# A change to a kernel

A Trainium2 kernel in raw Bass. Each change is traced through the code before it is run; then its result is given, and at the end why.

## The kernel

This version passes the check below. Parts that the changes do not touch are left out, as marked.

~~~python
import numpy as np
import concourse.bass as bass
from concourse import mybir
import itertools
from contextlib import ExitStack
def layer_kernel(nc, x, Wq, Wdkv, Wuk, Wuv, ln_g, ln_b, Wo_h, Wo, bo,
                 gate_w, gate_b, expert_w, expert_b, out):
    f32, f16, u32, i32 = mybir.dt.float32, mybir.dt.float16, mybir.dt.uint32, mybir.dt.int32
    ALU, ACT, AX = mybir.AluOpType, mybir.ActivationFunctionType, mybir.AxisListType.X
    ds = bass.ds
    B, S, E = x.shape
    H, L, HD = Wdkv.shape
    NE = gate_w.shape[1]
    P = 128
    KB = E // P
    HK = P // HD
    CH = 512
    CT = CH // P
    NC = S // CH
    ST = S // P
    BH = B * H
    V1 = HD + 1
    SCALE = 1.0 / float(L) ** 0.5
    WS = 256.0
    TOP = 2
    NT = B * ST
    HPB = P // HD
    PT = -(-(NT * TOP + NE - 1) // 2) * 2
    MS = 64.0
    AHEAD_G = 4
    LOWEST = -3.0e38
    FAR = 32768.0
    EPS = 1e-5
    q_dram = nc.dram_tensor("q_pieces", (2, BH * HD, S), f16, kind="Internal").ap()
    k_dram = nc.dram_tensor("k_pieces", (2, BH * HD, S), f16, kind="Internal").ap()
    v_dram = nc.dram_tensor("v_rows", (BH, P, ST, V1), f32, kind="Internal").ap()
    xn_dram = nc.dram_tensor("xn_rows", (NT * P, 2 * E), f16, kind="Internal").ap()
    id_dram = nc.dram_tensor("token_of_place", (P * PT, 1), u32, kind="Internal").ap()
    den_dram = nc.dram_tensor("denominators", (BH, 2, S), f32, kind="Internal").ap()
    inv_dram = nc.dram_tensor("inverses", (BH, S), f32, kind="Internal").ap()
    row_dram = nc.dram_tensor("maxima_rows", (BH, NC, S // NC), f16, kind="Internal").ap()
    comb_dram = nc.dram_tensor("output_pieces", (P, 2 * KB * E), f16, kind="Internal").ap()
    y_dram = nc.dram_tensor("expert_rows", (PT * P, E), f32, kind="Internal").ap()
    ctx = ExitStack()
    with ctx:
        def sb(name, shape, dt):
            return ctx.enter_context(nc.sbuf_tensor(name, shape, dt))
        def sem(name):
            return ctx.enter_context(nc.semaphore(name))
# ... lines 50 to 64 left out
        deny = sb("deny", [P, P], f16)
        later = sb("later", [P, P], f16)
# ... lines 67 to 112 left out
        logits = tR(NT * NE).rearrange("p (g e) -> p g e", e=NE)
        from_end = tR(NE)
        tA = carve(arena1)
        x_in = [tA(CT * E).rearrange("p (t c) -> p t c", t=CT) for _ in range(2)]
# ... lines 117 to 133 left out
        q_st = [tB(S, f16) for _ in range(2)]
        k_st = [tB(S, f16) for _ in range(2)]
        v_sb = [tB(ST * V1).rearrange("p (j f) -> p j f", j=ST) for _ in range(2)]
        ot = [tB(CH) for _ in range(2)]
        PMS = NC
        TR = 32
        pm = sb("pm", [P, NC, CT, PMS], f32)
        mx = sb("mx", [P, NC, CT], f32)
        mx16 = sb("mx16", [P, NC, TR], f16)
        mxT = sb("mxT", [P, NC, TR], f16)
# ... lines 144 to 162 left out
        OUT_RING = 8
# ... lines 164 to 172 left out
        PS = ctx.enter_context(nc.psum_tensor("PS", [P, 8, CH], f32))
        OUT_SEMS = [f"{name}{q}" for name in ("xc_in", "out_done", "yg_in") for q in range(OUT_RING)]
# ... lines 175 to 187 left out
        def linker(engine, semaphore, base=0):
            n = [0]
            def link(ins):
                n[0] += 1
                ins.then_inc(semaphore, 1)
                engine.wait_ge(semaphore, count(base + n[0]))
            return link, n
        START = 4
        FROM_ZERO = ["id_zero", "id_done", "ids_in", "xg_in0", "xg_in1", "xg_in2", "xg_in3"] + OUT_SEMS[-OUT_RING:]
        def count(n):
            return n + START
        def start(engine, part):
            for semaphore in [s[name] for name in s if name not in FROM_ZERO][part::5]:
                engine.sem_inc(semaphore, START)
        def wait_stored(engine):
            for h in range(2):
                engine.wait_ge(s[f"q_out{h}"], count(16 * 2 * B * NC))
                engine.wait_ge(s[f"k_out{h}"], count(16 * 2 * B * NC))
                engine.wait_ge(s[f"x_out{h}"], count(16 * B * NC))
                engine.wait_ge(s[f"v_out{h}"], count(16 * NC))
        block = ctx.enter_context(nc.Block())
        x_v = x.rearrange("b (g p) d -> b p g d", p=P)
        q_v = q_dram.rearrange("z (b k r) s -> z b r k s", b=B, k=KB)
        k_v = k_dram.rearrange("z (b k r) s -> z b r k s", b=B, k=KB)
        v_v = v_dram.rearrange("(b h) r j f -> b r h (j f)", b=B)
        xn_v = xn_dram.rearrange("(b g p) d -> b p g d", b=B, p=P)
# ... lines 214 to 220 left out
        PER_IT = B * CT
        def ahead_tile(i, p, o, more):
            q = p + o
            if q < 0 or (q >= PER_IT and not more):
                return None
            ii = i + q // PER_IT
            q %= PER_IT
            return ii * PER_IT + q, q // CT, q % CT, ii
        def run_tiles(engine, step):
            for p in range(-ROWS_AHEAD, 0):
                step(0, p, True)
            with engine.Fori(0, NC - 1) as i:
                for p in range(PER_IT):
                    step(i, p, True)
            for p in range(PER_IT):
                step(NC - 1, p, False)
        QUERIES_AHEAD, TURN_AHEAD, ROWS_AHEAD = 2, 3, 4
# ... lines 238 to 249 left out
        UNITS = head_units()
        NU = len(UNITS)
        LAST = {max(k for k, un in enumerate(UNITS) if un[0] == c): c for c in range(NC)}
        FIRST = {min(k for k, un in enumerate(UNITS) if un[0] == c): c for c in range(NC)}
        PIECES = [(i, p, min(CH, P * (i + 1) - CH * p)) for i in range(ST) for p in range(i // CT + 1)]
        NP_ = len(PIECES)
        FIRST_ROWS, BESIDE = 16, 3
        PV_LAG, ROW_LAG, BOUNCE_LAG, LOAD_FROM = 2, 1, 2, 1
        S1_FROM = 6
        MOVE_LAG, DEN_LAG, ADD_LAG, REC_LAG, INV_LAG, BACK_LAG = (PV_LAG + d for d in (1, 3, 5, 6, 7, 9))
        MUL_LAG, HI_LAG, LO_LAG, KEEP_LAG = (PV_LAG + d for d in (11, 14, 15, 17))
        HEAD_END = NU - 1
        OT_OUT = 16 * 3 * NC // 2
        SPLIT = (13, 14, 15)
        LEAD = range(KEEP_LAG + 1)
        SPAN = range(KEEP_LAG + 1, 2 * NU + KEEP_LAG + 1)
        SPAN4 = range(KEEP_LAG + 1, HPB * NU + KEEP_LAG + 1)
        assert KEEP_LAG < NU
        DIAG = {k: d for d, k in enumerate(k for k, un in enumerate(UNITS) if un[4])}
        ND = len(DIAG)
# ... lines 270 to 272 left out
        EXPS_TO = [sum(len(parts(q)) for q in range(k + 1)) for k in range(NU)]
        NX = EXPS_TO[-1]
        S2_RING, S1_RING = 3, 3
# ... lines 276 to 279 left out
        def s2_bank(k, x):
            return 3 + (EXPS_TO[k] - len(parts(k)) + x) % S2_RING
        S1_BANK = [n % S1_RING for n in range(NP_ - 1)] + [1]
        S1_BACK = [min(d for d in range(1, NP_) if S1_BANK[n - d] == S1_BANK[n]) for n in range(NP_)]
        COLS = [0]
        for un in UNITS:
            COLS.append(COLS[-1] + sum(un[2]))
        BY_SLOT = [NP_ * cols // COLS[-1] for cols in COLS]
        EARLY = NP_ - BY_SLOT[S1_FROM]
        def slot_pieces(k):
            return [divmod(n + EARLY, NP_) for n in range(BY_SLOT[k], BY_SLOT[k + 1])]
        MARKED, ROUTED, ROUTING_ITS = 12, 35 + NE + 1, 2
        COUNT_SLOT = 16
        CHUNK_END = {max(n for n, pc in enumerate(PIECES) if pc[0] // CT == c): c for c in range(NC)}
        @block.sync
        def _(sp):
            start(sp, 0)
# ... lines 297 to 303 left out
                sp.dma_start(bdo[r, :, r], Wo_h.rearrange("(k j) e d -> j e k d", j=HK)[j]).then_inc(s["wqo_in"], 16)
            for u in range(B):
                for h in range(2):
                    sp.dma_start(x_in[u][:, 2 * h:2 * h + 2], x_v[u][:, 2 * h:2 * h + 2, :]).then_inc(s[f"x_in{u}{h}"], 16)
            def step(i, p, more, last=False):
                at = ahead_tile(i, p, ROWS_AHEAD - 1, more)
                if at and at[2] % 2 and more and not (last and at[0] % PER_IT < p):
                    n, u, tl, ii = at
                    h = tl // 2
                    sp.wait_ge(s["xn_done"], count(n + 1))
                    sp.dma_start(x_in[u][:, 2 * h:2 * h + 2], x_v[u][:, ds((ii + 1) * CT + 2 * h, 2), :]
                                 ).then_inc(s[f"x_in{u}{h}"], 16)
                at = ahead_tile(i, p, 0, more)
                if at and at[2] % 2:
                    n, u, tl, ii = at
                    h = tl // 2
                    sp.wait_ge(s["kl_done"], count(n + 1))
                    for z, a in enumerate((k_hi, k_lo)):
                        sp.dma_start(k_v[z][u][:, :, ds(ii * CH + h * 2 * P, 2 * P)],
                                     a[:, :, h * 2 * P:(h + 1) * 2 * P]).then_inc(s[f"k_out{h}"], 16)
                    if tl == CT - 1:
                        sp.wait_ge(s["v_done"], count(n + 1))
                        sp.dma_start(v_v[u][:, :, ds(ii * (CT * V1), CT * V1)],
                                     v_st[u].rearrange("p h t f -> p h (t f)")).then_inc(s[f"v_out{u}"], 16)
                at = ahead_tile(i, p, ROWS_AHEAD, more)
                if at and at[2] % 2:
                    n, u, tl, ii = at
                    h = tl // 2
                    sp.wait_ge(s["xl_done"], count(n + 1))
                    sp.dma_start(xn_v[u][:, ds(ii * CT + h * 2, 2), :],
                                 x16[:, h * 2:h * 2 + 2].rearrange("p t z c -> p t (z c)")).then_inc(s[f"x_out{h}"], 16)
                at = ahead_tile(i, p, QUERIES_AHEAD, more)
                if at and at[2] % 2:
                    n, u, tl, ii = at
                    h = tl // 2
                    sp.wait_ge(s["ql_done"], count(n + 1))
                    for z, a in enumerate((q_hi, q_lo)):
                        sp.dma_start(q_v[z][u][:, :, ds(ii * CH + h * 2 * P, 2 * P)],
                                     a[:, :, h * 2 * P:(h + 1) * 2 * P]).then_inc(s[f"q_out{h}"], 16)
            for p in range(-ROWS_AHEAD, 0):
                step(0, p, True)
            with sp.Fori(0, NC - 2) as i:
                for p in range(PER_IT):
                    step(i, p, True)
            for p in range(PER_IT):
                step(NC - 2, p, True, last=True)
            def first_head(u):
                for z in range(2):
                    sp.wait_ge(s[f"q_out{z}"], count(32 * (B * NC - 1)))
                    sp.wait_ge(s[f"k_out{z}"], count(32 * (B * NC - 1)))
                sp.wait_ge(s["v_out0"], count(16 * NC))
                sp.wait_ge(s["b_zero"], count(1))
                for n in range(3):
                    sp.dma_start(q_st[u][HD * n:HD * (n + 1), :], q_dram[n // 2][u * HD:(u + 1) * HD, :]).then_inc(s[f"ld{u}"], 16)
                    sp.dma_start(k_st[u][HD * n:HD * (n + 1), :], k_dram[n % 2][u * HD:(u + 1) * HD, :]).then_inc(s[f"ld{u}"], 16)
                sp.dma_start(v_sb[u], v_dram[u]).then_inc(s[f"lv{u}"], 16)
            for p in range(PER_IT):
                step(NC - 1, p, False)
                if p == PER_IT - 2:
                    first_head(0)
            first_head(1)
            def max_row(sh, w, c):
                sp.wait_ge(s["mx_done"], count(sh * NC + c + 1))
                sp.sem_inc(s["step_at"], 1)
                sp.dma_start(row_dram[ds(sh, 1), c].rearrange("o (r b i) -> (o b) r i", r=CT, i=TR), mxT[0:P:TR // CT, c, :]
                             ).then_inc(s[f"row_out{c}"], 16)
            def row_back(sh, w, c):
                sp.wait_ge(s[f"row_out{c}"], count((sh + 1) * 16))
                sp.sem_inc(s["step_at"], 1)
                sp.dma_start(q_st[w][3 * HD:3 * HD + 1, c * CH:(c + 1) * CH], row_dram[ds(sh, 1), c]).then_inc(s[f"row_in{c}"], 16)
            def ot_moves(hd, u, c):
                o = ot[c % 2]
# ... lines 376 to 384 left out
            def heads(j, more, span):
                for kk in span:
                    w, k = divmod(kk, NU)
                    hd, u = j * HPB + w, w % 2
                    hk = kk - BOUNCE_LAG
                    if 0 <= hk and (hk < HPB * NU or more):
                        for ahead, n in slot_pieces(hk % NU):
                            if n in CHUNK_END and (hk // NU + ahead < HPB or more):
                                w, c = hk // NU + ahead, CHUNK_END[n]
                                row_back(j * HPB + w, w % 2, c)
                    hk = kk - ROW_LAG
                    if 0 <= hk and (hk < HPB * NU or more):
                        for ahead, n in slot_pieces(hk % NU):
                            if n in CHUNK_END and (hk // NU + ahead < HPB or more):
                                max_row(j * HPB + hk // NU + ahead, (hk // NU + ahead) % 2, CHUNK_END[n])
                    w = kk // NU
                    hk = kk - MOVE_LAG
                    if 0 <= hk and (hk < HPB * NU or more) and hk % NU in LAST:
                        ot_moves(j * HPB + hk // NU, hk // NU % 2, LAST[hk % NU])
                    hk = kk - DEN_LAG
                    if 0 <= hk and hk % NU == HEAD_END:
                        hd = j * HPB + hk // NU
                        for par in range(2):
                            sp.wait_ge(s[f"ot_out{par}"], count((hd + 1) * OT_OUT))
                            sp.sem_inc(s["step_at"], 1)
                        sp.wait_ge(s["rden_done"], count(hd))
                        sp.sem_inc(s["step_at"], 1)
                        sp.dma_start(den[:], den_dram[ds(hd, 1)].rearrange("o a (p f) -> p (o a) f", p=P)).then_inc(s["den_in"], 16)
                    hk = kk - INV_LAG
                    if 0 <= hk and hk % NU == HEAD_END:
                        hd = j * HPB + hk // NU
                        sp.wait_ge(s["rden_done"], count(hd + 1))
                        sp.sem_inc(s["step_at"], 1)
                        sp.dma_start(inv_dram[ds(hd, 1)].rearrange("o (p f) -> (o p) f", p=P), rden[:]).then_inc(s["inv_out"], 16)
                    hk = kk - BACK_LAG
                    if 0 <= hk and hk % NU == HEAD_END:
                        hd = j * HPB + hk // NU
                        sp.wait_ge(s["inv_out"], count((hd + 1) * 16))
                        sp.sem_inc(s["step_at"], 1)
                        sp.wait_ge(s["o_lo_done"], count(hd))
                        sp.sem_inc(s["step_at"], 1)
                        sp.dma_start(inv, inv_dram[ds(hd, 1)].to_broadcast([HD, S])
                                     ).then_inc(s["inv_in"], 16)
                    hk = kk - KEEP_LAG
                    if 0 <= hk and hk % NU == HEAD_END and (hk // NU < HPB - 1 or more):
                        keep(j, hk // NU)
# ... lines 431 to 451 left out
            def expert_rows(i):
                for u in range(2):
                    sp.wait_ge(s["y_done"], count(i * 2 + u + 1))
                    sp.dma_start(y_dram[ds((i * 2 + u) * P, P), :], y_sb[u]).then_inc(s[f"y_st{u}"], 16)
            for i in range(BESIDE + 2):
                expert_rows(i)
# ... lines 458 to 476 left out
        def _(pool):
# ... lines 478 to 512 left out
            g.tensor_scalar(from_end, iota[:, 0:NE], -1.0, float(NE), ALU.mult, ALU.add).then_inc(s["b_zero"], 1)
            def step(i, p, more):
                at = ahead_tile(i, p, ROWS_AHEAD, more)
                if at:
                    n, u, tl, ii = at
                    pool.wait_ge(s["xh_done"], count(n + 1))
                    g.tensor_tensor(x16[:, tl, 1], xn[:, tl], x16[:, tl, 0], ALU.subtract).then_inc(s["xl_done"], 1)
                at = ahead_tile(i, p, QUERIES_AHEAD, more)
                if at:
                    n, u, tl, ii = at
                    pool.wait_ge(s["rs_done"], count(n + 1))
                    pool.wait_ge(s["tr2_ps"], count(n - 1))
                    g.tensor_tensor(xr[tl % 2].rearrange("p (h d) -> p h d", h=H), xn[:, tl, :].rearrange("p (h d) -> p h d", h=H),
                                    rs[tl % 2][:].unsqueeze(2).to_broadcast([P, H, HD]), ALU.mult).then_inc(s["xr_done"], 1)
# ... lines 527 to 575 left out
            FREE = [kk for kk in SPAN if kk % NU not in DIAG and kk % NU not in SPLIT
                    and (kk - ADD_LAG) % NU != HEAD_END and (kk - LO_LAG) % NU != HEAD_END]
            IDS_IN = ROUTING_ITS - (-TOP * NT // len(FREE))
            def heads(it, more, span, ids_from):
                for kk in span:
                    if (kk < 2 * NU or more) and kk % NU in SPLIT:
                        split(it, kk)
                    if (kk < 2 * NU or more) and kk % NU in DIAG:
                        mask(it, kk)
                    hk = kk - ADD_LAG
                    if 0 <= hk and hk % NU == HEAD_END and (hk // NU < 1 or more):
                        add_halves(it * 2 + hk // NU, hk // NU)
                    hk = kk - LO_LAG
                    if 0 <= hk and hk % NU == HEAD_END and (hk // NU < 1 or more):
                        low_part(it * 2 + hk // NU)
                    if kk == NU + FIRST_ROWS and not more:
                        pool.wait_ge(s["ids_in"], 16)
                        pool.wait_ge(s["stage_free"], count(BH))
                        gather(0, 0)
                    if ids_from is not None and kk in FREE and ids_from + FREE.index(kk) < TOP * NT:
                        write_id(ids_from + FREE.index(kk))
# ... lines 597 to 629 left out
        def _(act):
# ... lines 631 to 648 left out
            def step(i, p, more):
                at = ahead_tile(i, p, 0, more)
                if at:
                    n, u, tl, ii = at
                    act.wait_ge(s["tr2_ps"], count(n + 1))
                    act.wait_ge(s["vv_ps"], count(n - 1))
                    a.activation(xrT[tl % 2].rearrange("p k c -> p (k c)"), PS[:, 4, :], ACT.Copy).then_inc(s["xrt_done"], 1)
                at = ahead_tile(i, p, ROWS_AHEAD, more)
                if at:
                    n, u, tl, ii = at
                    act.wait_ge(s["xn_done"], count(n + 1))
                    act.wait_ge(s["tp_ps"], count(n - CT + 1))
                    act.wait_ge(s[f"x_out{tl // 2}"], count((ii * B + u) * 16))
                    a.activation(x16[:, tl, 0], xn[:, tl], ACT.Copy).then_inc(s["xh_done"], 1)
                at = ahead_tile(i, p, QUERIES_AHEAD, more)
                if at:
                    n, u, tl, ii = at
                    act.wait_ge(s["q_ps"], count(n + 1))
                    act.wait_ge(s[f"q_out{tl // 2}"], count((ii * B + u) * 32))
                    a.activation(q_hi[:, :, tl * P:(tl + 1) * P], PS[:, 1, :].rearrange("p (k c) -> p k c", k=KB), ACT.Copy,
                                 scale=1.0 / WS).then_inc(s["qh_done"], 1)
                at = ahead_tile(i, p, TURN_AHEAD, more)
                if at:
                    n, u, tl, ii = at
                    act.wait_ge(s["tp_ps"], count(n + 1))
                    act.wait_ge(s["g_ps"], count(n - 1))
                    a.activation(xT[tl % 2].rearrange("p z k c -> p (z k c)"), PS[:, 2:4, :].rearrange("p z c -> p (z c)"),
                                 ACT.Copy).then_inc(s["xt_done"], 1)
                at = ahead_tile(i, p, QUERIES_AHEAD, more)
                if at:
                    n, u, tl, ii = at
                    act.wait_ge(s["var_done"], count(n + 1))
                    act.wait_ge(s["rs_done"], count(n - 1))
                    a.activation(sd[tl % 2][:], var[tl % 2][:], ACT.Sqrt, bias=eps[:], scale=1.0 / WS).then_inc(s["sd_done"], 1)
                at = ahead_tile(i, p, 0, more)
                if at:
                    n, u, tl, ii = at
                    act.wait_ge(s["k_ps"], count(n + 1))
                    act.wait_ge(s[f"k_out{tl // 2}"], count((ii * B + u) * 32))
                    a.activation(k_hi[:, :, tl * P:(tl + 1) * P], PS[:, 5, :].rearrange("p (k c) -> p k c", k=KB),
                                 ACT.Copy).then_inc(s["kh_done"], 1)
                    act.wait_ge(s["vv_ps"], count(n + 1))
                    act.wait_ge(s[f"v_out{u}"], count(ii * 16))
                    a.activation(v_st[u][:, :, tl, 0:HD], PS[:, 6, :].rearrange("p (h d) -> p h d", h=H),
                                 ACT.Copy).then_inc(s["v_done"], 1)
                at = ahead_tile(i, p, ROWS_AHEAD + 1, more)
                if at and at[2] == 0:
                    spread(at[3] * B + at[1], at[1])
# ... lines 697 to 726 left out
            def heads(it, more, span):
                for kk in span:
                    hk = kk - HI_LAG
                    if 0 <= hk and hk % NU == HEAD_END and (hk // NU < 1 or more):
                        high_part(it * 2 + hk // NU)
                    if kk < 2 * NU or more:
                        k = kk % NU
                        act.wait_ge(s["pv_done"], count(it * (2 * NU) + kk - 3))
                        for x, (a_, w) in enumerate(parts(k)):
                            act.wait_ge(s["s2_ps"], count(exps(it, kk) - len(parts(k)) + x + 1))
                            a.activation(probs[kk % 4][:, a_ * CH:a_ * CH + w], PS[:, s2_bank(k, x), 0:w], ACT.Exp,
                                         scale=SCALE).then_inc(s["exp_done"], 1)
                    pk = kk - PV_LAG
                    if kk < 2 * NU or more:
                        loads(it, kk, more)
                    if 0 <= pk and (pk < 2 * NU or more) and pk % NU in LAST:
                        q = (pk // NU) * NC + LAST[pk % NU]
                        act.wait_ge(s["pv_done"], count(it * (2 * NU) + pk + 1))
                        act.wait_ge(s[f"ot_out{q % 2}"], count((it * NC + q // 2) * (16 * 3)))
                        a.activation(ot[q % 2][0:2 * HD + V1, :], PS[0:2 * HD + V1, 6 + q % 2, :], ACT.Copy).then_inc(s["ot_done"], 1)
            heads(0, True, LEAD)
            with act.Fori(0, BH // 2 - 1) as it:
# ... lines 749 to 762 left out
        def _(dve):
# ... lines 764 to 766 left out
            def means(u, ii, tiles):
                for t in tiles:
                    if t % 2 == 0:
                        dve.wait_ge(s[f"x_in{u}{t // 2}"], count((ii + 1) * 16))
                    v.bn_stats(stats[:, t, :], x_in[u][:, t, :])
                if CT - 1 not in tiles:
# ... lines 773 to 779 left out
            def per_head(t):
                return t.rearrange("p (h d) -> p h d", h=H)
# ... lines 782 to 808 left out
            link(v.tensor_tensor(gwuk, bdo.rearrange("p k c -> p (k c)"), bv_bc[:], ALU.mult))
            v.reduce_sum(bo_c, gwuk.rearrange("p (k c) -> p k c", k=KB), AX).then_inc(s["boc_done"], 1)
            link(v.tensor_scalar(bdq, bdq, WS, None, ALU.mult))
            v.tensor_copy(bdg_hl[:, 0], bdg)
# ... lines 813 to 818 left out
            v.scalar_tensor_tensor(out=bo_bc[:], in0=PS[:, 2, :], scalar=1.0 / TOP, in1=bo_bc[:],
                                   op0=ALU.mult, op1=ALU.add).then_inc(s["bob_done"], 1)
            for k in range(KB):
                dve.wait_ge(s["comb_hi"], count(k + 1))
                v.scalar_tensor_tensor(out=comb_hl[:, 1, k, :], in0=PS[:, 4 + k, :], scalar=WS, in1=comb_hl[:, 0, k, :],
                                       op0=ALU.mult, op1=ALU.subtract).then_inc(s["comb_done"], 1)
            dve.wait_ge(s["consts"], count(1))
            for u in range(2):
                last = v.memset(v_st[u][:, :, :, HD:V1], 1.0)
            link(last)
            def step(i, p, more):
                at = ahead_tile(i, p, ROWS_AHEAD, more)
                if at and at[2] == 0:
                    n, u, tl, ii = at
                    lnk, cnt = linker(dve, s["dve_rows"], ii * B + u)
                    dve.wait_ge(s["sd4_done"], count(ii * B + u + 1))
                    lnk(v.reciprocal(rs4[:, u, :], sd4[:]))
                if at:
                    n, u, tl, ii = at
                    dve.wait_ge(s["xr_done"], count(n - CT + 1))
                    v.tensor_scalar(xn[:, tl, :], x_in[u][:, tl, :], mv[:, u, tl, 0:1], rs4[:, u, tl:tl + 1],
                                    ALU.subtract, ALU.mult).then_inc(s["xn_done"], 1)
                at = ahead_tile(i, p, QUERIES_AHEAD, more)
                if at:
                    n, u, tl, ii = at
                    dve.wait_ge(s["y_ps"], count(n + 1))
                    dve.wait_ge(s["sd_done"], count(n - 1))
                    v.tensor_tensor(prod, PS[:, 0, :], xn[:, tl, :], ALU.mult).then_inc(s["prod_done"], 1)
                at = ahead_tile(i, p, QUERIES_AHEAD, more)
                if at:
                    n, u, tl, ii = at
                    dve.wait_ge(s["prod_done"], count(n + 1))
                    v.reduce_sum(var[tl % 2][:], prod.rearrange("p (h d) -> p h d", h=H), AX).then_inc(s["var_done"], 1)
                    dve.wait_ge(s["qh_done"], count(n + 1))
                    v.scalar_tensor_tensor(out=q_lo[:, :, tl * P:(tl + 1) * P], in0=PS[:, 1, :].rearrange("p (k c) -> p k c", k=KB),
                                           scalar=1.0 / WS, in1=q_hi[:, :, tl * P:(tl + 1) * P],
                                           op0=ALU.mult, op1=ALU.subtract).then_inc(s["ql_done"], 1)
                at = ahead_tile(i, p, ROWS_AHEAD + 4, more)
                if at and at[2] < CT - 1:
                    means(at[1], at[3], (at[2],) if at[2] < CT - 2 else (CT - 2, CT - 1))
                at = ahead_tile(i, p, QUERIES_AHEAD, more)
                if at:
                    n, u, tl, ii = at
                    dve.wait_ge(s["sd_done"], count(n + 1))
                    dve.wait_ge(s["xr_done"], count(n - 1))
                    v.reciprocal(rs[tl % 2][:], sd[tl % 2][:]).then_inc(s["rs_done"], 1)
                at = ahead_tile(i, p, 0, more)
                if at:
                    n, u, tl, ii = at
                    dve.wait_ge(s["kh_done"], count(n + 1))
                    c = slice(tl * P, (tl + 1) * P)
                    v.tensor_tensor(k_lo[:, :, c], PS[:, 5, :].rearrange("p (k c) -> p k c", k=KB), k_hi[:, :, c],
                                    ALU.subtract).then_inc(s["kl_done"], 1)
                at = ahead_tile(i, p, QUERIES_AHEAD, more)
                if at and at[2] == CT - 1:
                    mine = logits[:, ds(ii * CT + u * ST, CT), :]
                    dve.wait_ge(s["g_ps"], count(n + 1))
                    G = PS[:, 7, 0:CT * 2 * NE].rearrange("p (t z e) -> p t z e", t=CT, z=2)
                    v.scalar_tensor_tensor(out=mine, in0=G[:, :, 0, :], scalar=1.0 / WS,
                                           in1=gb_bc[:].unsqueeze(1).to_broadcast([P, CT, NE]),
                                           op0=ALU.mult, op1=ALU.add).then_inc(s["dve_gates"], 1)
                    dve.wait_ge(s["dve_gates"], count(ii * B + u + 1))
                    v.scalar_tensor_tensor(out=mine, in0=G[:, :, 1, :], scalar=1.0 / WS, in1=mine,
                                           op0=ALU.mult, op1=ALU.add).then_inc(s["lg_done"], 1)
            run_tiles(dve, step)
            def routing(n):
# ... lines 885 to 956 left out
                else:
                    last = v.tensor_scalar(expert_of[:], r_exp, float(NE - 1), None, ALU.min)
                last.then_inc(s["routed"], 1)
            dve.wait_ge(s["b_zero"], count(1))
            def piece(sh, n):
                i, p, w = PIECES[n]
                c, r = divmod(i, CT)
                dve.wait_ge(s["s1_ps"], count(sh * NP_ + n + 1))
                v.reduce_max(pm[:, c, r, p:p + 1], PS[:, S1_BANK[n], 0:w], AX).then_inc(s["s1_done"], 1)
                if n in CHUNK_END:
                    lnk, cnt = linker(dve, s["dveM"], (sh * NC + c) * 2)
                    dve.wait_ge(s["s1_done"], count(sh * NP_ + n + 1))
                    lnk(v.reduce_max(mx[:, c, :], pm[:, c, :, :], AX))
                    lnk(v.tensor_scalar(mx16[:, c, 0:TR:TR // CT], mx[:, c, :], 1.0 / MS, None, ALU.mult))
                    dve.wait_ge(s[f"row_in{c}"], count(sh * 16))
                    v.transpose(mxT[:, c, :], mx16[:, c, :]).then_inc(s["mx_done"], 1)
            def invert(hd):
                lnk, cnt = linker(dve, s["dveN"], hd)
                dve.wait_ge(s["den_in"], count((hd + 1) * 16))
                dve.wait_ge(s["inv_out"], count(hd * 16))
                lnk(v.tensor_tensor(den[:, 0], den[:, 0], den[:, 1], ALU.add))
                v.reciprocal(rden[:], den[:, 0]).then_inc(s["rden_done"], 1)
            def scale(hd, u):
                dve.wait_ge(s["inv_in"], count((hd + 1) * 16))
                dve.wait_ge(s["sum_done"], count(hd + 1))
                v.tensor_tensor(inv, inv, pair[u][:, 0], ALU.mult).then_inc(s["mul_done"], 1)
            def heads(it, more, span):
                for kk in span:
                    if kk < 2 * NU or more:
                        u, k = divmod(kk, NU)
                        for ahead, n in slot_pieces(k):
                            if u + ahead < 2 or more:
                                piece(it * 2 + u + ahead, n)
                    hk = kk - REC_LAG
                    if 0 <= hk and hk % NU == HEAD_END:
                        invert(it * 2 + hk // NU)
                    hk = kk - MUL_LAG
                    if 0 <= hk and hk % NU == HEAD_END and (hk // NU < 1 or more):
                        scale(it * 2 + hk // NU, hk // NU)
            for n in range(EARLY):
                piece(0, n)
            for kk in LEAD:
                heads(0, True, [kk])
# ... lines 1000 to 1015 left out
            def rows(i):
                for u in range(2):
# ... lines 1018 to 1021 left out
                    v.scalar_tensor_tensor(out=y_sb[u], in0=PS[:, u, :], scalar=1.0 / (WS * TOP),
                                           in1=eb_bc[:, ds(e, 1), :].rearrange("p e c -> p (e c)"),
                                           op0=ALU.mult, op1=ALU.add).then_inc(s["half_done"], 1)
                    dve.wait_ge(s["half_done"], count(n + 1))
                    v.scalar_tensor_tensor(out=y_sb[u], in0=y_sb[u], scalar=0.0, in1=bo_bc[:],
# ... lines 1027 to 1046 left out
        def _(pe):
# ... lines 1048 to 1078 left out
            pe.wait_ge(s["comb_done"], count(KB))
            pe.wait_ge(s["gates_done"], count(1))
            pe.wait_ge(s["bd_done"], count(1))
            def step(i, p, more):
                at = ahead_tile(i, p, 0, more)
                if at:
                    n, u, tl, ii = at
                    pe.wait_ge(s["xr_done"], count(n + 1))
                    pe.wait_ge(s["xrt_done"], count(n))
                    for k in range(KB):
                        last = t.transpose(PS[:, 4, k * P:(k + 1) * P], xr[tl % 2][:, k * P:(k + 1) * P], ident[:])
                    last.then_inc(s["tr2_ps"], 1)
                at = ahead_tile(i, p, QUERIES_AHEAD, more)
                if at:
                    n, u, tl, ii = at
                    pe.wait_ge(s["xt_done"], count(n + 1))
                    pe.wait_ge(s["prod_done"], count(n))
                    x_ = xT[tl % 2]
                    pairs = ((0, 0), (1, 0), (0, 1))
                    for k in range(KB):
                        for q, (z, w) in enumerate(pairs):
                            last = t.matmul(PS[:, 0, k * P:(k + 1) * P], x_[:, z, k, :], bdg_hl[:, w, k, :],
                                            start=q == 0, stop=q == len(pairs) - 1)
                    last.then_inc(s["y_ps"], 1)
                    pe.wait_ge(s["ql_done"], count(n))
                    for k in range(KB):
                        for q, (z, w) in enumerate(pairs):
                            last = t.matmul(PS[:, 1, k * P:(k + 1) * P], bdq_hl[:, w, k, :], x_[:, z, k, :],
                                            start=q == 0, stop=q == len(pairs) - 1)
                    last.then_inc(s["q_ps"], 1)
                    if tl == 0:
                        pe.wait_ge(s["lg_done"], count(ii * B + u))
                    for k in range(KB):
                        for z in range(2):
                            last = t.matmul(PS[:, 7, tl * 2 * NE:(tl + 1) * 2 * NE], x_[:, z, k, :],
                                            gw_hl[:, k].rearrange("p y e -> p (y e)"),
                                            start=(k, z) == (0, 0), stop=(k, z) == (KB - 1, 1))
                    last.then_inc(s["g_ps"], 1)
                at = ahead_tile(i, p, TURN_AHEAD, more)
                if at:
                    n, u, tl, ii = at
                    pe.wait_ge(s["xl_done"], count(n + 1))
                    pe.wait_ge(s["xt_done"], count(n))
                    for z in range(2):
                        for k in range(KB):
                            last = t.matmul(PS[:, 2 + z, k * P:(k + 1) * P], x16[:, tl, z, k * P:(k + 1) * P], ident16[:],
                                            start=True, stop=True)
                    last.then_inc(s["tp_ps"], 1)
                at = ahead_tile(i, p, 0, more)
                if at:
                    n, u, tl, ii = at
                    pe.wait_ge(s["kl_done"], count(n))
                    R_ = P - P // KB + 2
                    t.matmul(PS[:, 5, :], bk_rows[0:R_, :], bk_pick[0:R_, :], start=True, stop=False)
                    pe.wait_ge(s["xrt_done"], count(n + 1))
                    for k in range(KB):
                        last = t.matmul(PS[:, 5, k * P:(k + 1) * P], bdk[:, k, :], xrT[tl % 2][:, k, :], start=False, stop=k == KB - 1)
                    last.then_inc(s["k_ps"], 1)
                    pe.wait_ge(s["v_done"], count(n))
                    for k in range(KB):
                        last = t.matmul(PS[:, 6, k * P:(k + 1) * P], xrT[tl % 2][:, k, :], bdv[:, k, :], start=True, stop=True)
                    last.then_inc(s["vv_ps"], 1)
            run_tiles(pe, step)
            pe.wait_ge(s["b_zero"], count(1))
            pe.wait_ge(s["prod_done"], count(NT))
            pe.wait_ge(s["ql_done"], count(NT))
            pe.wait_ge(s["xt_done"], count(NT))
            pe.wait_ge(s["xrt_done"], count(NT))
            def halves(bank, cols, lhsT, rhs, start, stop):
                for h in range(0, P, P // 2):
                    last = t.matmul(PS[h:h + P // 2, bank, cols], lhsT[:, h:h + P // 2], rhs, start=start, stop=stop)
                return last
            def piece(sh, w, n, first):
                i, p, wd = PIECES[n]
                if not (first and n < S1_RING):
                    pe.wait_ge(s["s1_done"], count(sh * NP_ + n + 1 - S1_BACK[n]))
                diag = p == i // CT
                last = halves(S1_BANK[n], slice(0, wd), q_st[w][0:3 * HD, i * P:(i + 1) * P], k_st[w][0:3 * HD, p * CH:p * CH + wd],
                              True, not diag)
                if diag:
                    last = halves(S1_BANK[n], slice(wd - P, wd), deny[:], later[:], False, True)
                last.then_inc(s["s1_ps"], 1)
            def heads(it, more, span):
                for kk in span:
                    u, k = divmod(kk, NU)
                    beside = []
                    if kk < 2 * NU or more:
                        c, j, wds, off, _m = UNITS[k]
                        if k in FIRST:
                            pe.wait_ge(s[f"row_in{c}"], count((it * 2 + u + 1) * 16))
                        beside = [(ahead, n) for ahead, n in slot_pieces(k) if u + ahead < 2 or more]
                        if k == S1_FROM and beside:
                            pe.wait_ge(s[f"ld{(u + 1) % 2}"], count((it + 1 + (u + 1) // 2) * LOADS))
                        lone = len(parts(k)) == 1
                        for a in range(2):
                            x = 0 if lone else a
                            if a == x:
                                pe.wait_ge(s["exp_done"], count(exps(it, kk) - len(parts(k)) + x + 1 - S2_RING))
                            at = a * off if lone else 0
                            last = halves(s2_bank(k, x), slice(at, at + wds[a]), k_st[u % 2][0:3 * HD + 1, (j + a) * P:(j + a + 1) * P],
                                          q_st[u % 2][0:3 * HD + 1, (c + 1) * CH - wds[a]:(c + 1) * CH], True, True)
                            if a == 1 or not lone:
                                last.then_inc(s["s2_ps"], 1)
                            if a == 0 and beside:
                                ahead, n = beside[0]
                                piece(it * 2 + u + ahead, (u + ahead) % 2, n, False)
                    pk = kk - PV_LAG
                    if 0 <= pk and (pk < 2 * NU or more):
                        pu, p_ = divmod(pk, NU)
                        c, j, wds, off, _m = UNITS[p_]
                        if p_ in DIAG:
                            pe.wait_ge(s["mask_done"], count((it * 2 + pu) * ND + DIAG[p_] + 1))
                            if p_ == 0:
                                pe.wait_ge(s[f"lv{pu % 2}"], count((it + pu // 2 + 1) * 16))
                        else:
                            pe.wait_ge(s["exp_done"], count(exps(it, pk)))
                        if p_ in FIRST:
                            pe.wait_ge(s["ot_done"], count(it * (2 * NC) + pu * NC + c - 1))
                        for a in range(2):
                            rows_ = slice(2 * HD * a, 2 * HD * a + V1)
                            last = t.matmul(PS[rows_, 6 + c % 2, CH - wds[a]:CH], v_sb[pu % 2][:, j + a, :],
                                            probs[pk % 4][:, a * off:a * off + wds[a]],
                                            start=p_ in FIRST, stop=p_ in LAST)
                        last.then_inc(s["pv_done"], 1)
                    for ahead, n in beside[1:]:
                        piece(it * 2 + u + ahead, (u + ahead) % 2, n, False)
            LOADS = 6 * 16
            pe.wait_ge(s["ld0"], count(LOADS))
            for n in range(EARLY):
                piece(0, 0, n, True)
            pe.wait_ge(s["kl_done"], count(NT))
            pe.wait_ge(s["v_done"], count(NT))
            pe.wait_ge(s["lg_done"], count(B * NC))
            heads(0, True, LEAD[:COUNT_SLOT + 1])
# ... lines 1213 to 1271 left out
_INS = ["x", "Wq", "Wdkv", "Wuk", "Wuv", "ln_g", "ln_b", "Wo_h", "Wo", "bo", "gate_w", "gate_b", "expert_w", "expert_b"]
def kernel(L0_attn_x, L0_attn_Wq, L0_attn_Wdkv, L0_attn_Wuk, L0_attn_Wuv, L0_attn_ln_g, L0_attn_ln_b, L0_attn_Wo_h,
# ... lines 1274 to 1282 left out
    for name, value in zip(_INS, given):
        a = _np.ascontiguousarray(value)
        arrays[f"in_{name}"] = a
        args.append(nc.dram_tensor(f"in_{name}", a.shape, _mybir.dt.from_np(a.dtype), kind="ExternalInput").ap())
    out = nc.dram_tensor("out_0", tuple(L0_attn_x.shape), _mybir.dt.float32, kind="ExternalOutput").ap()
# ... lines 1288 to 1291 left out
~~~

## The check

Each version is built for the chip and then run in the instruction-level simulator with its race detector on. The run must end, and the outputs must be finite and agree with the reference within bounds. A version can fail by a data race, a semaphore race, a deadlock, NaN or inf, wrong values, a read of memory that it has not written, or a refusal by the build. The simulator fills memory that was never written with NaN and refuses most reads of bytes that still belong to an earlier tile.

## Change 1, to the kernel above

~~~diff
--- before.py
+++ after.py
@@ -290,6 +290,7 @@
             return [divmod(n + EARLY, NP_) for n in range(BY_SLOT[k], BY_SLOT[k + 1])]
         MARKED, ROUTED, ROUTING_ITS = 12, 35 + NE + 1, 2
         COUNT_SLOT = 16
+        LOADS, WITH_TILE = 6 * 16, S1_RING
         CHUNK_END = {max(n for n, pc in enumerate(PIECES) if pc[0] // CT == c): c for c in range(NC)}
         @block.sync
         def _(sp):
@@ -304,64 +305,64 @@
                 sp.dma_start(bdo[r, :, r], Wo_h.rearrange("(k j) e d -> j e k d", j=HK)[j]).then_inc(s["wqo_in"], 16)
             for u in range(B):
                 for h in range(2):
-                    sp.dma_start(x_in[u][:, 2 * h:2 * h + 2], x_v[u][:, 2 * h:2 * h + 2, :]).then_inc(s[f"x_in{u}{h}"], 16)
-            def step(i, p, more, last=False):
+                    at = u * CT + 2 * h
+                    sp.dma_start(x_in[u][:, 2 * h:2 * h + 2], x_v[0][:, at:at + 2, :]).then_inc(s[f"x_in{u}{h}"], 16)
+            def step(i, p, more):
                 at = ahead_tile(i, p, ROWS_AHEAD - 1, more)
-                if at and at[2] % 2 and more and not (last and at[0] % PER_IT < p):
+                if at and at[2] % 2 and at[3] + 1 < NC:
                     n, u, tl, ii = at
                     h = tl // 2
+                    b, part = divmod((ii + 1) * B + u, NC)
                     sp.wait_ge(s["xn_done"], count(n + 1))
-                    sp.dma_start(x_in[u][:, 2 * h:2 * h + 2], x_v[u][:, ds((ii + 1) * CT + 2 * h, 2), :]
+                    sp.dma_start(x_in[u][:, 2 * h:2 * h + 2], x_v[b][:, part * CT + 2 * h:part * CT + 2 * h + 2, :]
                                  ).then_inc(s[f"x_in{u}{h}"], 16)
                 at = ahead_tile(i, p, 0, more)
                 if at and at[2] % 2:
                     n, u, tl, ii = at
                     h = tl // 2
+                    b, part = divmod(ii * B + u, NC)
                     sp.wait_ge(s["kl_done"], count(n + 1))
                     for z, a in enumerate((k_hi, k_lo)):
-                        sp.dma_start(k_v[z][u][:, :, ds(ii * CH + h * 2 * P, 2 * P)],
+                        sp.dma_start(k_v[z][b][:, :, part * CH + h * 2 * P:part * CH + (h + 1) * 2 * P],
                                      a[:, :, h * 2 * P:(h + 1) * 2 * P]).then_inc(s[f"k_out{h}"], 16)
                     if tl == CT - 1:
                         sp.wait_ge(s["v_done"], count(n + 1))
-                        sp.dma_start(v_v[u][:, :, ds(ii * (CT * V1), CT * V1)],
+                        sp.dma_start(v_v[b][:, :, part * CT * V1:(part + 1) * CT * V1],
                                      v_st[u].rearrange("p h t f -> p h (t f)")).then_inc(s[f"v_out{u}"], 16)
                 at = ahead_tile(i, p, ROWS_AHEAD, more)
                 if at and at[2] % 2:
                     n, u, tl, ii = at
                     h = tl // 2
+                    b, part = divmod(ii * B + u, NC)
                     sp.wait_ge(s["xl_done"], count(n + 1))
-                    sp.dma_start(xn_v[u][:, ds(ii * CT + h * 2, 2), :],
+                    sp.dma_start(xn_v[b][:, part * CT + h * 2:part * CT + h * 2 + 2, :],
                                  x16[:, h * 2:h * 2 + 2].rearrange("p t z c -> p t (z c)")).then_inc(s[f"x_out{h}"], 16)
                 at = ahead_tile(i, p, QUERIES_AHEAD, more)
                 if at and at[2] % 2:
                     n, u, tl, ii = at
                     h = tl // 2
+                    b, part = divmod(ii * B + u, NC)
                     sp.wait_ge(s["ql_done"], count(n + 1))
                     for z, a in enumerate((q_hi, q_lo)):
-                        sp.dma_start(q_v[z][u][:, :, ds(ii * CH + h * 2 * P, 2 * P)],
+                        sp.dma_start(q_v[z][b][:, :, part * CH + h * 2 * P:part * CH + (h + 1) * 2 * P],
                                      a[:, :, h * 2 * P:(h + 1) * 2 * P]).then_inc(s[f"q_out{h}"], 16)
             for p in range(-ROWS_AHEAD, 0):
                 step(0, p, True)
-            with sp.Fori(0, NC - 2) as i:
-                for p in range(PER_IT):
-                    step(i, p, True)
-            for p in range(PER_IT):
-                step(NC - 2, p, True, last=True)
             def first_head(u):
                 for z in range(2):
-                    sp.wait_ge(s[f"q_out{z}"], count(32 * (B * NC - 1)))
-                    sp.wait_ge(s[f"k_out{z}"], count(32 * (B * NC - 1)))
-                sp.wait_ge(s["v_out0"], count(16 * NC))
+                    sp.wait_ge(s[f"q_out{z}"], count(32 * NC))
+                    sp.wait_ge(s[f"k_out{z}"], count(32 * NC))
+                    sp.wait_ge(s[f"v_out{z}"], count(16 * (NC // B)))
                 sp.wait_ge(s["b_zero"], count(1))
                 for n in range(3):
                     sp.dma_start(q_st[u][HD * n:HD * (n + 1), :], q_dram[n // 2][u * HD:(u + 1) * HD, :]).then_inc(s[f"ld{u}"], 16)
                     sp.dma_start(k_st[u][HD * n:HD * (n + 1), :], k_dram[n % 2][u * HD:(u + 1) * HD, :]).then_inc(s[f"ld{u}"], 16)
                 sp.dma_start(v_sb[u], v_dram[u]).then_inc(s[f"lv{u}"], 16)
-            for p in range(PER_IT):
-                step(NC - 1, p, False)
-                if p == PER_IT - 2:
-                    first_head(0)
-            first_head(1)
+            for i in range(NC):
+                for p in range(PER_IT):
+                    step(i, p, i < NC - 1)
+                    if i == NC - 1 and p in (0, CT):
+                        first_head(p // CT)
             def max_row(sh, w, c):
                 sp.wait_ge(s["mx_done"], count(sh * NC + c + 1))
                 sp.sem_inc(s["step_at"], 1)
@@ -826,6 +827,18 @@
             for u in range(2):
                 last = v.memset(v_st[u][:, :, :, HD:V1], 1.0)
             link(last)
+            def piece(sh, n):
+                i, p, w = PIECES[n]
+                c, r = divmod(i, CT)
+                dve.wait_ge(s["s1_ps"], count(sh * NP_ + n + 1))
+                v.reduce_max(pm[:, c, r, p:p + 1], PS[:, S1_BANK[n], 0:w], AX).then_inc(s["s1_done"], 1)
+                if n in CHUNK_END:
+                    lnk, cnt = linker(dve, s["dveM"], (sh * NC + c) * 2)
+                    dve.wait_ge(s["s1_done"], count(sh * NP_ + n + 1))
+                    lnk(v.reduce_max(mx[:, c, :], pm[:, c, :, :], AX))
+                    lnk(v.tensor_scalar(mx16[:, c, 0:TR:TR // CT], mx[:, c, :], 1.0 / MS, None, ALU.mult))
+                    dve.wait_ge(s[f"row_in{c}"], count(sh * 16))
+                    v.transpose(mxT[:, c, :], mx16[:, c, :]).then_inc(s["mx_done"], 1)
             def step(i, p, more):
                 at = ahead_tile(i, p, ROWS_AHEAD, more)
                 if at and at[2] == 0:
@@ -869,9 +882,14 @@
                     c = slice(tl * P, (tl + 1) * P)
                     v.tensor_tensor(k_lo[:, :, c], PS[:, 5, :].rearrange("p (k c) -> p k c", k=KB), k_hi[:, :, c],
                                     ALU.subtract).then_inc(s["kl_done"], 1)
+                if not more and p >= PER_IT - 2:
+                    if p == PER_IT - 2:
+                        dve.wait_ge(s["b_zero"], count(1))
+                    for n in range(WITH_TILE * (p + 2 - PER_IT), WITH_TILE * (p + 3 - PER_IT)):
+                        piece(0, n)
                 at = ahead_tile(i, p, QUERIES_AHEAD, more)
                 if at and at[2] == CT - 1:
-                    mine = logits[:, ds(ii * CT + u * ST, CT), :]
+                    mine = logits[:, ds((ii * B + u) * CT, CT), :]
                     dve.wait_ge(s["g_ps"], count(n + 1))
                     G = PS[:, 7, 0:CT * 2 * NE].rearrange("p (t z e) -> p t z e", t=CT, z=2)
                     v.scalar_tensor_tensor(out=mine, in0=G[:, :, 0, :], scalar=1.0 / WS,
@@ -957,19 +975,6 @@
                 else:
                     last = v.tensor_scalar(expert_of[:], r_exp, float(NE - 1), None, ALU.min)
                 last.then_inc(s["routed"], 1)
-            dve.wait_ge(s["b_zero"], count(1))
-            def piece(sh, n):
-                i, p, w = PIECES[n]
-                c, r = divmod(i, CT)
-                dve.wait_ge(s["s1_ps"], count(sh * NP_ + n + 1))
-                v.reduce_max(pm[:, c, r, p:p + 1], PS[:, S1_BANK[n], 0:w], AX).then_inc(s["s1_done"], 1)
-                if n in CHUNK_END:
-                    lnk, cnt = linker(dve, s["dveM"], (sh * NC + c) * 2)
-                    dve.wait_ge(s["s1_done"], count(sh * NP_ + n + 1))
-                    lnk(v.reduce_max(mx[:, c, :], pm[:, c, :, :], AX))
-                    lnk(v.tensor_scalar(mx16[:, c, 0:TR:TR // CT], mx[:, c, :], 1.0 / MS, None, ALU.mult))
-                    dve.wait_ge(s[f"row_in{c}"], count(sh * 16))
-                    v.transpose(mxT[:, c, :], mx16[:, c, :]).then_inc(s["mx_done"], 1)
             def invert(hd):
                 lnk, cnt = linker(dve, s["dveN"], hd)
                 dve.wait_ge(s["den_in"], count((hd + 1) * 16))
@@ -993,7 +998,7 @@
                     hk = kk - MUL_LAG
                     if 0 <= hk and hk % NU == HEAD_END and (hk // NU < 1 or more):
                         scale(it * 2 + hk // NU, hk // NU)
-            for n in range(EARLY):
+            for n in range(2 * WITH_TILE, EARLY):
                 piece(0, n)
             for kk in LEAD:
                 heads(0, True, [kk])
@@ -1079,6 +1084,20 @@
             pe.wait_ge(s["comb_done"], count(KB))
             pe.wait_ge(s["gates_done"], count(1))
             pe.wait_ge(s["bd_done"], count(1))
+            def halves(bank, cols, lhsT, rhs, start, stop):
+                for h in range(0, P, P // 2):
+                    last = t.matmul(PS[h:h + P // 2, bank, cols], lhsT[:, h:h + P // 2], rhs, start=start, stop=stop)
+                return last
+            def piece(sh, w, n, first):
+                i, p, wd = PIECES[n]
+                if not (first and n < S1_RING):
+                    pe.wait_ge(s["s1_done"], count(sh * NP_ + n + 1 - S1_BACK[n]))
+                diag = p == i // CT
+                last = halves(S1_BANK[n], slice(0, wd), q_st[w][0:3 * HD, i * P:(i + 1) * P], k_st[w][0:3 * HD, p * CH:p * CH + wd],
+                              True, not diag)
+                if diag:
+                    last = halves(S1_BANK[n], slice(wd - P, wd), deny[:], later[:], False, True)
+                last.then_inc(s["s1_ps"], 1)
             def step(i, p, more):
                 at = ahead_tile(i, p, 0, more)
                 if at:
@@ -1088,6 +1107,15 @@
                     for k in range(KB):
                         last = t.transpose(PS[:, 4, k * P:(k + 1) * P], xr[tl % 2][:, k * P:(k + 1) * P], ident[:])
                     last.then_inc(s["tr2_ps"], 1)
+                if not more and p >= PER_IT - 2:
+                    if p == PER_IT - 2:
+                        pe.wait_ge(s["b_zero"], count(1))
+                        pe.wait_ge(s["prod_done"], count(NT))
+                        pe.wait_ge(s["ql_done"], count(NT))
+                        pe.wait_ge(s["xt_done"], count(NT))
+                        pe.wait_ge(s["ld0"], count(LOADS))
+                    for n in range(WITH_TILE * (p + 2 - PER_IT), WITH_TILE * (p + 3 - PER_IT)):
+                        piece(0, 0, n, True)
                 at = ahead_tile(i, p, QUERIES_AHEAD, more)
                 if at:
                     n, u, tl, ii = at
@@ -1139,25 +1167,6 @@
                         last = t.matmul(PS[:, 6, k * P:(k + 1) * P], xrT[tl % 2][:, k, :], bdv[:, k, :], start=True, stop=True)
                     last.then_inc(s["vv_ps"], 1)
             run_tiles(pe, step)
-            pe.wait_ge(s["b_zero"], count(1))
-            pe.wait_ge(s["prod_done"], count(NT))
-            pe.wait_ge(s["ql_done"], count(NT))
-            pe.wait_ge(s["xt_done"], count(NT))
-            pe.wait_ge(s["xrt_done"], count(NT))
-            def halves(bank, cols, lhsT, rhs, start, stop):
-                for h in range(0, P, P // 2):
-                    last = t.matmul(PS[h:h + P // 2, bank, cols], lhsT[:, h:h + P // 2], rhs, start=start, stop=stop)
-                return last
-            def piece(sh, w, n, first):
-                i, p, wd = PIECES[n]
-                if not (first and n < S1_RING):
-                    pe.wait_ge(s["s1_done"], count(sh * NP_ + n + 1 - S1_BACK[n]))
-                diag = p == i // CT
-                last = halves(S1_BANK[n], slice(0, wd), q_st[w][0:3 * HD, i * P:(i + 1) * P], k_st[w][0:3 * HD, p * CH:p * CH + wd],
-                              True, not diag)
-                if diag:
-                    last = halves(S1_BANK[n], slice(wd - P, wd), deny[:], later[:], False, True)
-                last.then_inc(s["s1_ps"], 1)
             def heads(it, more, span):
                 for kk in span:
                     u, k = divmod(kk, NU)
@@ -1202,10 +1211,9 @@
                         last.then_inc(s["pv_done"], 1)
                     for ahead, n in beside[1:]:
                         piece(it * 2 + u + ahead, (u + ahead) % 2, n, False)
-            LOADS = 6 * 16
-            pe.wait_ge(s["ld0"], count(LOADS))
-            for n in range(EARLY):
+            for n in range(2 * WITH_TILE, EARLY):
                 piece(0, 0, n, True)
+            pe.wait_ge(s["xrt_done"], count(NT))
             pe.wait_ge(s["kl_done"], count(NT))
             pe.wait_ge(s["v_done"], count(NT))
             pe.wait_ge(s["lg_done"], count(B * NC))
~~~

### Trace

1. Hunks in order.
- Shared scope: `LOADS, WITH_TILE = 6 * 16, S1_RING`, so 96 and 3.
- SP: the chunk in slot `u` of iteration `ii` becomes number `ii * B + u`, split by `divmod(.., NC)` into batch and part. This touches the x, k, v, xn and q DMAs. The `Fori` is unrolled.
- SP: `first_head` waits for smaller counts and moves to p = 0 and p = CT of the last iteration.
- DVE: `piece` is defined earlier, pieces 0..5 run in the last two tile steps, and the `logits` index changes. The `b_zero` wait moves.
- PE: `halves` and `piece` are defined earlier, pieces 0..5 run in the last two steps, the waits move, and `xrt_done` comes later.

2. Sizes. `TR` = 32 and `3*HD+1` rows suit HD = 32. E = 512 gives KB = 4, and CT = 4. With B = 2, PER_IT = 8. S is not printed; NC = 4 fits `KEEP_LAG < NU` (19 < 20 units of row pairs), and is used below. Head h of batch b sits at `b*H + h`.

3. Does every chunk get loaded once?
- Prologue: u=0 loads tiles 0..3 of batch 0, and u=1 has `at` = 4 and 6, tiles 4..7.
- Step, ii=0: u=0 gives divmod(2,4) = (0,2), u=1 gives (0,3).
- ii=1: (1,0) and (1,1). ii=2: (1,2) and (1,3). At ii=3, `at[3] + 1 < NC` is false.
- In SP iteration i=2 with p=6, q=9 gives ii=3 and nothing is loaded, as the old `last` test did.
Eight chunks are loaded once each, and the overwrite still follows `xn_done` of the half.

4. Do the stores and logits agree? The same ii and u give `divmod(ii*B+u, 4)` in the k, v, xn and q stores. Chunk 5 is (1,1): k columns 512..1023 of batch 1, v columns CT*V1 onward, and xn tiles 4..7. Logits use `(ii*B+u)*CT` = 20, which is 1*ST+4 with ST = 16. The maximum is 28, ending at 32 = NT. All agree. The biases and weights in the printed compute do not depend on the batch; `spread` is left out.

5. Can `first_head` read q_dram, k_dram or v_dram too early? It reads heads 0 and 1, both batch 0, chunks 0..3. Each half of a chunk adds 32 to `q_out{h}`, so four make 128 = `32 * NC`. Could partial increments of chunk 4 fill a missing share of chunk 3, as the Trainium skill's DMA page warns for a shared semaphore? ACT waits `q_out{tl // 2}` at `count((ii * B + u) * 32)` before writing `q_hi`. SP issues that chunk's store only after `ql_done`, which follows ACT's write. Chunk 4 therefore starts with 128 already complete. `k_out` has the same chain through `kh_done` and `kl_done`.

6. For v, slot u carries chunks u and u+2 of batch 0, so two stores give 32 = `16 * (NC // B)`. ACT waits `v_out{u}` at `count(ii * 16)`, which is 32 before the ii=2 write, so the third store cannot fill the count. The new wait covers both slots, as needed because batch 0 now lies in both. Batch 1 stores still in flight touch other rows (512 and up in q and k). Later consumers' `wait_stored` totals are unchanged: 16*2*8 for q and k, 64 for each v.

7. SBUF destinations. Do q_st, k_st or v_sb share bytes with live phase buffers? At (3,0) x_in[1], xT and q_hi are still in use, while the old slot 0 load came at p = 6. The arena lines between 117 and 133 are left out, so this cannot be settled fully. What prints: `first_head` waits `b_zero`, and that increment on Pool precedes Pool's tile steps, so the zeroing in that arena predates the tiles. Nothing printed shows an alias.

8. PSUM for pieces 0..5. `S1_BANK` gives 0,1,2,0,1,2. At PE p=6 with `more` false, `ahead_tile` for 2 and 3 ahead gives q = 8 and 9, hence None, so no y, q, gate or turn matmul follows. Bank 0 was last read by `prod`, bank 1 by `q_lo` after `q_hi`, banks 2 and 3 by ACT's `xT` copy. The waits `prod_done`, `ql_done` and `xt_done` at NT stand before piece 0. The transpose ahead of them uses bank 4, and the k and v matmuls behind use banks 5 and 6. The PSUM skill page forbids two engines on one bank and quadrant; here none meet.

9. Do those PE waits close a cycle? `prod_done` and `ql_done` of tile 31 come from DVE's p=5, fed by PE's p=5. `xt_done` comes from ACT p=4. `ld0` reaches 96 from SP's p=0, whose `first_head` waits only for batch 0 stores and `b_zero`. None depends on PE's p=6.

10. The interleave at p=6. PE: transpose tile 30, pieces 0,1,2 without a wait (`first and n < S1_RING`), then k of tile 30. DVE: `k_lo` of tile 30 needs `kh_done`, fed by that k matmul, then it reads pieces 0..2. At p=7 PE piece 3 needs `s1_done` 3+1-3 = 1, given by DVE after `k_lo` of tile 30, whose matmul is already issued. Piece 5 needs 3. PE then issues k of tile 31, and DVE takes `k_lo` 31 followed by pieces 3,4,5. No cycle appears.

11. Piece 3 is `CHUNK_END` for c=0 (pieces 0..3 are i=0..3, p=0). DVE then reduces `pm[:, 0]`, using linker base 0, and `row_in0` at count(0). The `b_zero` wait now stands before piece 0, preserving the old guard. Writes of pm's unused columns are left out, but no statement stood between `run_tiles` and the old pieces except definitions and that wait. The `s1_done` and `dveM` waits still cover DVE read-after-write.

12. Do six early pieces fit in EARLY? NP_ = 40. The first six units hold at most 6*1024 of 17536 columns, so `BY_SLOT[6]` is at most 14 and EARLY at least 26. The remaining ranges start at 6 on both engines, so `s1_ps` and `s1_done` stay in step.

13. Moved waits. `xrt_done` at NT guards bank 4, first reused by `s2_bank` in `heads`, and it now stands before `heads(0, ...)`. `kl_done`, `v_done` and `lg_done` remain there for banks 5, 6 and 7. `deny` and `later` are read from p=6 after `b_zero` and the DVE and ACT waits. `LOADS` is no longer assigned inside the PE function, so its closure finds the shared value. `piece` precedes `step` on both engines.

14. Weighing. No certain fault was found. The riskiest new access is `first_head(0)` reading batch 0 of q_dram and v_dram three quarters through the tiles; ACT's `q_out` and `v_out` waits before overwriting the staging buffers close it. The left-out arena layout keeps some risk of a data race. The forecast is a pass.

Verdict before the run: it passes the check (chance of passing: 84 in 100).

### Result

The version passed the check. It also gave the right result on a Trainium2 chip.

## Why change 1 passed

A near version deadlocked:

~~~text
DeadlockException: Deadlock detected!
simulate(): machine quiescent with 43 timeline(s) still parked — deadlock:
  core 0 I-1586: parked on SemWait { wait: SyncWait { sync_type: semaphore, id: 186, ant_name: Some("exp_done"), wait_mode: sem_ge_imm, wait_value: Some(6), wait_reg: None }, receive_overhead_ns: 8 }
  core 0 I-287: parked on SemWait { wait: SyncWait { sync_type: semaphore, id: 155, ant_name: Some("kl_done"), wait_mode: sem_ge_imm, wait_value: Some(36), wait_reg: None }, receive_overhead_ns: 0 }
[cut]
~~~

From that version to this one:

~~~diff
--- before.py
+++ after.py
@@ -291,5 +291,5 @@
         MARKED, ROUTED, ROUTING_ITS = 12, 35 + NE + 1, 2
         COUNT_SLOT = 16
-        LOADS, WITH_TILE = 6 * 16, 4
+        LOADS, WITH_TILE = 6 * 16, S1_RING
         CHUNK_END = {max(n for n, pc in enumerate(PIECES) if pc[0] // CT == c): c for c in range(NC)}
         @block.sync
~~~

The easiest place to break is the p = 6 tile step, where the same in-order PE and DVE streams carry both pieces and K tiles. PE issues its pieces before the K matmul of tile 30. DVE issues `k_lo` of tile 30 before piece 0, and `k_lo` needs `kh_done`, which needs that matmul. So PE may issue there only pieces that need no `s1_done`. `if not (first and n < S1_RING)` exempts 0, 1 and 2, and `WITH_TILE = ..., S1_RING` issues exactly those. At p = 7, pieces 3, 4 and 5 need 1, 2 and 3 reductions, which DVE makes after `k_lo` of tile 30; its matmul is already issued.

With 4, PE also meets piece 3 at p = 6. `S1_BACK` is 3, so it waits for one `s1_done`. DVE's first reduction stands behind `k_lo` of tile 30, whose matmul is behind piece 3: a cycle. The message shows `kl_done` parked at 36, which is START 4 plus 32 tiles; likely this is SP's store wait for the last pair. `exp_done` at 6 is a later consumer, likely starved. The printed part does not name the `s1_done` wait. The rule comes from the code's wait and issue order.

The trace in hindsight. The forecast was right. Step 10 decided it: pieces 0, 1, 2 pass without a wait, and piece 3 needs `s1_done` 1 only at p = 7. Step 9 closes the waits in front of them. Recounted: 40 pieces, 17536 columns, EARLY at least 26, 128 for `q_out` and 32 for `v_out`; the parked value 36 fits NT = 32. Step 14 ranks `first_head(0)` as the riskiest access, while the near version broke at the ring that step 10 traced. Step 7's doubt about shared arena bytes rested on left-out lines; the pass under the race detector settles it for the simulator, and the chip run gave right values. Steps 2 and 12 also took the unit layout from partly left-out code.

To carry over. When work on a ring of buffers is moved into a loop step ahead of that step's own producer, check that the number issued there does not exceed the ring entries free without a wait, if the consumer frees entries only after that producer's result.
